# A change to a kernel

A Trainium2 kernel in Tile for eight cores. Each change is traced through the code before it is run; then its result is given, and at the end why.

## The inputs

From the reference program:

~~~python
kernel_name = 'mk_prb_d2_jaxref_r4_730af6'
~~~

The reference program's inputs, by name, type and shape, before any split over the cores:

~~~text
L0_attn_x: bfloat16 [1, 4096, 256]
L0_attn_W_q: bfloat16 [256, 256]
L0_attn_W_k: bfloat16 [256, 256]
L0_attn_W_v: bfloat16 [256, 256]
L0_attn_W_g: bfloat16 [256, 256]
L0_attn_W_o: bfloat16 [256, 256]
L0_attn_log_decay: bfloat16 [256]
L0_ffn_expert_sel: bfloat16 [16, 256]
L0_ffn_keys: bfloat16 [16, 256, 128]
L0_ffn_values: bfloat16 [16, 128, 256]
L1_attn_Wg: bfloat16 [4, 256, 256]
L1_attn_bg: bfloat16 [4, 256]
L1_attn_Wv: bfloat16 [4, 256, 256]
L1_attn_bv: bfloat16 [4, 256]
L1_attn_Wd: bfloat16 [4, 256, 256]
L1_attn_bd: bfloat16 [4, 256]
L1_attn_gate_W: bfloat16 [256, 4]
L1_ffn_gate_w: bfloat16 [8, 256]
L1_ffn_gate_b: bfloat16 [8]
L1_ffn_expert_bias: bfloat16 [8]
L1_ffn_w1: bfloat16 [8, 256, 1024]
L1_ffn_b1: bfloat16 [8, 1024]
L1_ffn_w2: bfloat16 [8, 1024, 256]
L1_ffn_b2: bfloat16 [8, 256]
~~~

## The kernel

This version passes the check below.

~~~python
from contextlib import ExitStack
import concourse.bass as bass
import concourse.tile as tile
from concourse import mybir
from concourse.libnrt import PhysicalAddress
from concourse.replica_groups import get_dma_mask_from_physical, logical_to_physical_core_id
BF = mybir.dt.bfloat16
F32 = mybir.dt.float32
F16 = mybir.dt.float16
I32 = mybir.dt.int32
A = mybir.AluOpType
ACT = mybir.ActivationFunctionType
AX = mybir.AxisListType
NT = 4
NB = 15
NS = NB * 64
PAIRS = [range(b, min(b + 2, NB)) for b in range(0, NB, 2)]
class Pinned:
    on = False
    def __init__(self, tc, engine):
        self.tc, self.engine = tc, engine
    def __getattr__(self, name):
        call = getattr(self.engine, name)
        def pinned(*args, **kw):
            ins = call(*args, **kw)
            return self.tc.keep_in_program_order(ins) if self.on else ins
        return pinned
GROUPS = [list(range(8))]
def input_shard_spec():
    return {"L0_attn_x": (None, ("core_a", "core_b", "hbm"), None)}
def kernel(tc, ins, outs):
    nc = tc.nc
    ins = {k: v[:] for k, v in ins.items()}
    out = outs[0]
    Pinned.on = False
    PE, DVE, AC = (Pinned(tc, e) for e in (nc.tensor, nc.vector, nc.scalar))
    x_in = ins["L0_attn_x"]
    pid = nc.vector.partition_id()
    with ExitStack() as st:
        cp = st.enter_context(tc.sbuf_pool(name="const", bufs=1))
        wp = st.enter_context(tc.sbuf_pool(name="work", bufs=1))
        sp = st.enter_context(tc.sbuf_pool(name="stream", bufs=3))
        zp = st.enter_context(tc.sbuf_pool(name="zs", bufs=5))
        dp = st.enter_context(tc.tile_pool(name="dram", bufs=1, space=bass.MemoryType.DRAM))
        pm = st.enter_context(tc.psum_pool(name="pm", bufs=4))
        pa = st.enter_context(tc.psum_pool(name="pa", bufs=1))
        ps = st.enter_context(tc.psum_pool(name="ps", bufs=2))
        def sb(shape, dt, name, pool=wp, tag=None):
            return pool.tile(shape, dt, name=name, tag=tag or name)
        def mm(o, l, r, start, stop):
            return PE.matmul(o, l, r, start=start, stop=stop, skip_group_check=True)
        def after(later, earlier, kind=mybir.DependencyClass.NoSync):
            tc.add_manual_dep(later.ins, earlier.ins.name, mybir.DependencyInfo(kind, mybir.DependencyReason.DATA), reason="queue order")
        x = sb([128, NT, 256], BF, "x")
        xr = x_in[0].rearrange("(j p) d -> p j d", p=128)
        nc.sync.dma_start(out=x[:, 0:2], in_=xr[:, 0:2])
        nc.scalar.dma_start(out=x[:, 2:4], in_=xr[:, 2:4])
        W5 = sb([128, 5, 2, 256], BF, "W5", cp)
        w5 = {}
        for i, n in enumerate(("q", "k", "g", "v", "o")):
            src = ins["L0_attn_W_" + n]
            w5[n] = W5[:, i]
            nc.sync.dma_start(out=w5[n], in_=src.rearrange("(o p) d -> p o d", p=128) if n == "o" else src.rearrange("(p o) d -> p o d", o=2))
        sm24 = sb([24, 256], BF, "sm24", cp)
        nc.scalar.dma_start(out=sm24[0:16, :], in_=ins["L0_ffn_expert_sel"])
        nc.scalar.dma_start(out=sm24[16:24, :], in_=ins["L1_ffn_gate_w"])
        ld = sb([128, 1], BF, "ld", cp)
        nc.scalar.dma_start(out=ld[:], in_=ins["L0_attn_log_decay"][0:1].partition_broadcast(128))
        keys = sb([128, 16, 2, 128], BF, "keys", tag="T4a")
        for q in range(2):
            nc.sync.dma_start(out=keys[:, q * 8:(q + 1) * 8], in_=ins["L0_ffn_keys"][q * 8:(q + 1) * 8].rearrange("e (p k) h -> p e k h", k=2))
        vals = sb([128, 16, 256], BF, "vals", tag="T4b")
        def load_vals(q):
            return nc.sync.dma_start(out=vals[:, q * 8:(q + 1) * 8], in_=ins["L0_ffn_values"][q * 8:(q + 1) * 8].rearrange("e h v -> h e v"))
        load_vals(0)
        ones = sb([128, 128], BF, "ones", cp)
        nc.vector.memset(ones[:], 1.0)
        mhalf = sb([128, NT], F32, "mhalf", cp)
        nc.vector.memset(mhalf[:], -0.5)
        warm = sb([128, 1], F32, "warm", cp)
        nc.scalar.activation(out=warm[:], in_=mhalf[:, 0:1], func=ACT.Sigmoid)
        pw = ps.tile([128, 4, 128], F32, name="pt")
        for i in range(8):
            mm(pw[:], ones[:], ones[:].unsqueeze(1).broadcast_to([128, 4, 128]), start=True, stop=True)
        ident = sb([128, 128], BF, "ident", cp)
        nc.gpsimd.affine_select(out=ident[:], in_=ones[:], pattern=[[1, 128]], compare_op=A.is_equal, fill=0.0, base=0, channel_multiplier=-1)
        class LN:
            def __init__(self, src, name):
                self.src = src
                self.last = None
                self.xn = sb([128, NT, 256], BF, name + "xn")
                self.xT = sb([128, 2, 512], BF, name + "xT")
                self.mv = sb([128, NT, 2], F32, name + "mv")
                self.rs = sb([128, NT], F32, name + "rs")
            def stats(self, js):
                for j in js:
                    st6 = sp.tile([128, 6], F32, name="st6")
                    bn = nc.vector.bn_stats(out=st6[:], in_=self.src[:, j])
                    if j == js[0] and self.last is not None:
                        after(bn, self.last)
                    nc.vector.bn_aggr(out=self.mv[:, j], in_=st6[:])
                s = slice(js[0], js[-1] + 1)
                self.last = nc.vector.tensor_scalar(out=self.rs[:, s], in0=self.mv[:, s, 1], scalar1=1e-5, scalar2=None, op0=A.add)
                nc.gpsimd.tensor_tensor(out=self.rs[:, s], in0=self.rs[:, s], in1=mhalf[:, s], op=A.pow)
            def norm(self, js):
                for j in js:
                    nc.vector.tensor_scalar(out=self.xn[:, j], in0=self.src[:, j], scalar1=self.mv[:, j, 0:1], scalar2=self.rs[:, j:j + 1], op0=A.subtract, op1=A.mult)
            def turn(self, js, copy):
                n = len(js)
                ptt = ps.tile([128, 2, n, 128], BF, name="pt")
                for i, j in enumerate(js):
                    for k in range(2):
                        PE.transpose(ptt[:, k, i], self.xn[:, j, k::2], ident[:])
                return copy(out=self.xT[:, :, js[0] * 128:(js[-1] + 1) * 128], in_=ptt[:].rearrange("p k j t -> p k (j t)"))
        smT = sb([128, 2, 136], BF, "smT", cp)
        pt = ps.tile([128, 2, 136], F32, name="pt")
        for k in range(2):
            mm(pt[:, k, 0:128], sm24[:, k::2], ident[0:24, 0:16].unsqueeze(1).broadcast_to([24, 8, 16]), start=(k == 0), stop=False)
            mm(pt[:, k, 128:136], sm24[:, k::2], ident[0:24, 16:24], start=False, stop=(k == 1))
        nc.scalar.copy(out=smT[:], in_=pt[:])
        Msb = sb([128, 2, 256], BF, "Msb", cp)
        pM = pm.tile([128, 2, 256], F32, name="mm")
        for d1 in range(2):
            for o in range(2):
                mm(pM[:, d1], w5["q"][:, o, d1::2], w5["k"][:, o], start=(d1 == 0 and o == 0), stop=(d1 == 1 and o == 1))
        nc.scalar.copy(out=Msb[:], in_=pM[:])
        ln1 = LN(x, "a")
        for js in ((0, 1), (2, 3)):
            ln1.stats(js)
        for js, copy in (((0, 1), nc.scalar.copy), ((2, 3), nc.vector.tensor_copy)):
            ln1.norm(js)
            last_x = ln1.turn(js, copy)
        xT = ln1.xT
        wT = {}
        for n in ("v", "g", "o"):
            t = sb([128, 2, 256], BF, "wT_" + n, cp)
            pt = pa.tile([128, 2, 256], BF, name="pt_" + n, tag="acc1" if n == "g" else "acc0")
            for o in range(2):
                for k in range(2):
                    nc.tensor.transpose(pt[:, k, o * 128:(o + 1) * 128], w5[n][:, o, k::2], ident[:])
            (nc.scalar.copy if n == "g" else nc.vector.tensor_copy)(out=t[:], in_=pt[:])
            wT[n] = t
        m01 = sb([128, 128], BF, "m01", cp)
        nc.gpsimd.affine_select(out=m01[:], in_=ones[:], pattern=[[1, 128]], compare_op=A.is_ge, fill=0.0, base=0, channel_multiplier=-1)
        nc.gpsimd.affine_select(out=m01[:], in_=m01[:], pattern=[[-32, 4], [0, 32]], compare_op=A.is_ge, fill=0.0, base=0, channel_multiplier=1)
        dec = sb([128, 1], F32, "dec", cp)
        nc.scalar.activation(out=dec[:], in_=ld[:], func=ACT.Sigmoid)
        dmask = sb([128, 128], F32, "dmask", cp)
        dstep = sb([128, 128], F32, "dstep", cp)
        ds_ = nc.vector.tensor_scalar(out=dstep[:], in0=m01[:], scalar1=dec[:], scalar2=None, op0=A.mult)
        after(ds_, last_x)
        nc.vector.tensor_tensor_scan(out=dmask[:], data0=dstep[:], data1=ident[:], initial=0.0, op0=A.mult, op1=A.add)
        U = sb([128, 128], BF, "U", cp)
        nc.gpsimd.affine_select(out=U[:], in_=ones[:], pattern=[[1, 128]], compare_op=A.is_ge, fill=0.0, base=-1, channel_multiplier=-1)
        def iota(shape, dt, name, pattern, base, cm):
            t = sb(shape, dt, name, cp)
            nc.gpsimd.iota(t[:], pattern=pattern, base=base, channel_multiplier=cm, allow_small_or_imprecise_dtypes=True)
            return t
        iot = iota([128, NS], F16, "iot", [[1, NS]], 0, 0)
        k64 = iota([128, 7], F32, "k64", [[64, 7]], 64, 0)
        e64 = iota([128, 8], F32, "e64", [[64, 8]], 0, 0)
        eb = iota([128, 8], F32, "eb", [[-64, 8]], 448, 0)
        sidx = iota([128, 8], F32, "sidx", [[128, 8]], 0, 1)
        bidx = iota([128, 8], F32, "bidx", [[1, 8]], 0, 0)
        rsel = sb([128, 8, 9], BF, "rsel", cp)
        nc.gpsimd.affine_select(out=rsel[:], in_=ones[:, 0:72].rearrange("p (r i) -> p r i", i=9), pattern=[[1, 8], [-1, 9]], compare_op=A.is_equal, fill=0.0, base=0, channel_multiplier=0)
        rev = iota([128, 8], F32, "rev", [[-1, 8]], 8, 0)
        id16 = sb([128, 128], F16, "id16", cp)
        nc.gpsimd.tensor_copy(out=id16[:], in_=ident[:])
        f8 = sb([64, 8], F32, "f8", cp)
        f8_ = nc.vector.tensor_reduce(out=f8[:], in_=ident[0:64, 0:64].rearrange("p (e f) -> p f e", e=8), axis=AX.X, op=A.add)
        e8 = sb([64, 8], F32, "e8", cp)
        e8_ = nc.vector.tensor_reduce(out=e8[:], in_=ident[0:64, 0:64].rearrange("p (e f) -> p e f", e=8), axis=AX.X, op=A.add)
        nc.vector.tensor_tensor(out=e8[:], in0=e8[:], in1=bidx[0:64], op=A.mult)
        after(f8_, ds_)
        after(e8_, f8_)
        mysel = sb([128, 9], BF, "mysel", cp)
        my_ = nc.vector.tensor_copy(out=mysel[:], in_=rsel[:].rearrange("p r i -> p (r i)")[:, bass.ds(pid * 9, 9)])
        after(my_, e8_)
        pdv = sb([64, 1], F32, "pdv", cp)
        nc.vector.tensor_reduce(out=pdv[:], in_=e8[:], axis=AX.X, op=A.add)
        b24 = sb([24, 128], BF, "b24", cp)
        for i, n in enumerate(("bg", "bv", "bd")):
            nc.gpsimd.dma_start(out=b24[i * 8:(i + 1) * 8, :], in_=ins["L1_attn_" + n].rearrange("m (h p) -> (m h) p", p=128))
        b1n = sb([128, 128], BF, "b1n", cp)
        nc.gpsimd.memset(b1n[64:128], 0.0)
        nc.gpsimd.dma_start(out=b1n[0:64], in_=ins["L1_ffn_b1"].rearrange("e (f p) -> (e f) p", p=128))
        y = sb([128, 8, 256], BF, "y")
        nc.gpsimd.memset(y[64:128, 7], 0.0)
        nc.gpsimd.dma_start(out=y[64:72, 7], in_=ins["L1_ffn_b2"])
        gW = sb([128, 2, 4], BF, "gW", cp)
        nc.gpsimd.dma_start(out=gW[:], in_=ins["L1_attn_gate_W"].rearrange("(p k) m -> p k m", k=2))
        gb = sb([128, 2, 8], BF, "gb", cp)
        nc.gpsimd.dma_start(out=gb[:, 0], in_=ins["L1_ffn_gate_b"].partition_broadcast(128))
        nc.gpsimd.dma_start(out=gb[:, 1], in_=ins["L1_ffn_expert_bias"].partition_broadcast(128))
        gbs = sb([128, 12], F32, "gbs", cp)
        nc.gpsimd.memset(gbs[:, 8:12], 0.0)
        nc.gpsimd.tensor_tensor(out=gbs[:, 0:8], in0=gb[:, 0], in1=gb[:, 1], op=A.add)
        bT = sb([128, 88], F32, "bT", cp)
        r1 = sb([128, NT, 256], F32, "r1")
        for j in range(NT):
            nc.gpsimd.tensor_scalar(out=r1[:, j], in0=x[:, j], scalar1=ln1.mv[:, j, 0:1], scalar2=ln1.rs[:, j:j + 1], op0=A.subtract, op1=A.mult)
            nc.gpsimd.tensor_tensor(out=r1[:, j], in0=r1[:, j], in1=x[:, j], op=A.add)
        selT = sb([128, 512], BF, "selT")
        p = pm.tile([128, 512], F32, name="mm")
        for k in range(2):
            mm(p[:], smT[:, k, 0:128], xT[:, k], start=(k == 0), stop=(k == 1))
        nc.scalar.activation(out=selT[:], in_=p[:], func=ACT.Sigmoid)
        wa = {}
        for n in ("Wg", "Wv", "Wd"):
            wa[n] = sb([128, 4, 2, 256], BF, "a" + n, cp)
        def load_wa(m2, names=("Wg", "Wv", "Wd")):
            return [nc.sync.dma_start(out=wa[n][:, m2 * 2:m2 * 2 + 2], in_=ins["L1_attn_" + n][m2 * 2:m2 * 2 + 2].rearrange("m (p k) e -> p m k e", k=2)) for n in names]
        selb = [sb([128, 8, 512], BF, f"selb{i}", tag=("T10", "S0")[i]) for i in range(2)]
        last_val = load_vals(1)
        def spread(es):
            return [nc.vector.stream_shuffle(out=selb[e // 8][:, e % 8].bitcast(F32), in_=selT[:].bitcast(F32), mask=[e] * 32) for e in es]
        spread(range(6))
        def after_sel(d):
            after(d, last_val)
        for d in load_wa(0) + load_wa(1):
            after_sel(d)
        w1 = sb([128, 8, 2, 1024], BF, "w1", cp)
        w2 = sb([128, 8, 8, 256], BF, "w2", cp)
        for e in range(0, 8, 2):
            after_sel(nc.sync.dma_start(out=w1[:, e:e + 2], in_=ins["L1_ffn_w1"][e:e + 2].rearrange("e (p k) f -> p e k f", k=2)))
            after_sel(nc.sync.dma_start(out=w2[:, e:e + 2], in_=ins["L1_ffn_w2"][e:e + 2].rearrange("e (f p) d -> p e f d", p=128)))
        YT = sb([128, 2, 512], BF, "YT")
        gate = sb([128, 2, 512], BF, "gate")
        for o in range(2):
            p = pm.tile([128, 512], F32, name="mm")
            for k in range(2):
                mm(p[:], Msb[:, k, o::2], xT[:, k], start=(k == 0), stop=(k == 1))
            nc.scalar.copy(out=YT[:, o], in_=p[:])
        V = sb([128, NT, 256], BF, "V")
        for j2 in range(2):
            p = pm.tile([128, 2, 256], F32, name="mm")
            for j in range(2):
                for k in range(2):
                    jj = j2 * 2 + j
                    mm(p[:, j], xT[:, k, jj * 128:(jj + 1) * 128], wT["v"][:, k], start=(j == 0 and k == 0), stop=(j == 1 and k == 1))
            nc.scalar.copy(out=V[:, j2 * 2:j2 * 2 + 2], in_=p[:])
        for o in range(2):
            p = pm.tile([128, 512], F32, name="mm")
            for k in range(2):
                mm(p[:], wT["g"][:, k, o * 128:(o + 1) * 128], xT[:, k], start=(k == 0), stop=(k == 1))
            nc.scalar.activation(out=gate[:, o], in_=p[:], func=ACT.Sigmoid)
        ST = sb([128, NT, 128], BF, "ST")
        p = pm.tile([128, NT, 128], F32, name="mm")
        for j in range(NT):
            for k in range(2):
                mm(p[:, j], xT[:, k, j * 128:(j + 1) * 128], YT[:, k, j * 128:(j + 1) * 128], start=(j == 0 and k == 0), stop=(j == NT - 1 and k == 1))
        st_ = nc.vector.tensor_tensor(out=ST[:], in0=p[:], in1=dmask[:].unsqueeze(1).broadcast_to([128, NT, 128]), op=A.mult)
        for d in spread(range(6, 8)):
            after(d, st_)
        acc = [pa.tile([128, 2, 256], F32, name=f"acc{i}") for i in range(2)]
        scT = sb([128, 16, 512], BF, "scT", tag="T2")
        x1 = sb([128, NT, 256], F32, "x1")
        ln2 = LN(x1, "b")
        xT2 = ln2.xT
        def scores(hf, groups=range(8)):
            ts = slice(hf * 256, hf * 256 + 256)
            for e2 in groups:
                p = pm.tile([128, 2, 256], F32, name="mm")
                for i in range(2):
                    for k in range(2):
                        mm(p[:, i], keys[:, e2 * 2 + i, k], xT[:, k, ts], start=(i == 0 and k == 0), stop=(i == 1 and k == 1))
                o = scT[:, e2 * 2:e2 * 2 + 2, ts]
                sl = selb[e2 // 4][:, e2 % 4 * 2:e2 % 4 * 2 + 2, ts]
                if e2 % 2 or hf == 0:
                    nc.scalar.activation(out=o, in_=p[:], func=ACT.Relu)
                    nc.vector.tensor_tensor(out=o, in0=o, in1=sl, op=A.mult)
                else:
                    nc.vector.scalar_tensor_tensor(out=o, in0=p[:], scalar=0.0, in1=sl, op0=A.max, op1=A.mult)
        def val(j):
            o_ = acc[j % 2][:, j // 2]
            for o in range(2):
                mm(o_, gO[:, o, j * 128:(j + 1) * 128], wT["o"][:, o], start=(j < 2 and o == 0), stop=False)
            for e in range(16):
                mm(o_, scT[:, e, j * 128:(j + 1) * 128], vals[:, e], start=False, stop=(e == 15))
        def resid(j):
            nc.vector.tensor_tensor(out=x1[:, j], in0=acc[j % 2][:, j // 2], in1=r1[:, j], op=A.add)
        def ln2_of(j):
            resid(j)
            ln2.stats((j,))
            ln2.norm((j,))
        scores(0, range(2))
        gO = sb([128, 2, 512], BF, "gO")
        for o in range(2):
            p = pm.tile([128, NT, 128], F32, name="mm")
            for j in range(NT):
                mm(p[:, j], V[:, j, o * 128:(o + 1) * 128], ST[:, j], start=(j == 0), stop=(j == NT - 1))
            gO_ = nc.vector.tensor_tensor(out=gO[:, o], in0=p[:].rearrange("p j t -> p (j t)"), in1=gate[:, o], op=A.mult)
        scores(0, range(2, 4))
        for d in spread(range(8, 10)):
            after(d, gO_)
        scores(0, range(4, 5))
        for d in spread(range(10, 12)):
            after(d, gO_)
        for d in spread(range(12, 16)):
            after(d, gO_)
        scores(0, range(5, 8))
        PE.on = True
        def turn(j):
            ln2.turn((j,), nc.scalar.copy)
        scores(1, range(2))
        val(0)
        ln2_of(0)
        val(1)
        ln2_of(1)
        scores(1, range(2, 8))
        turn(0)
        val(2)
        ln2_of(2)
        turn(1)
        pt = ps.tile([128, 88], BF, name="pt")
        PE.transpose(pt[:, 0:24], b24[:], ident[0:24, 0:24])
        PE.transpose(pt[:, 24:88], b1n[0:64], ident[0:64, 0:64])
        nc.scalar.copy(out=bT[:], in_=pt[:])
        val(3)
        ln2_of(3)
        turn(2)
        xn2 = ln2.xn
        hA = sb([128, 2, 8, 512], BF, "hA", tag="T2")
        hs, Ac = hA[:, 0], hA[:, 1]
        snd = sb([128, 2, 8], F32, "snd")
        rcv = sb([128, 8, 16], F32, "rcv")
        SRC = (("Wg", ACT.Sigmoid), ("Wv", ACT.Tanh), ("Wd", ACT.Sigmoid))
        Z = [None] * 8
        def gate_v(c, lo, hi):
            zg, zv, _, xs = (t[:, lo:hi] for t in Z[c])
            (nc.gpsimd if c < 4 else DVE).tensor_tensor(out=xs, in0=zg, in1=zv, op=A.mult)
        def proj(c, lo, hi, between=()):
            m, h = c // 2, c % 2
            if Z[c] is None:
                Z[c] = [zp.tile([128, 512], F32 if n == "Wd" else BF, name="z" + n, bufs=5 if n == "Wd" else 4) for n, _ in SRC] + [zp.tile([128, 512], BF, name="xs")]
            n_ = hi - lo
            fit = 512 // n_
            banks = [pm.tile([128, 512], F32, name="mm") for _ in range(0, 3, fit)]
            pz = [banks[i // fit][:, i % fit * n_:(i % fit + 1) * n_] for i in range(3)]
            for i, (n, f) in enumerate(SRC):
                first, last = i % fit == 0, i % fit == fit - 1 or i == 2
                for k in range(2):
                    mm(pz[i], wa[n][:, m, k, h * 128:(h + 1) * 128], xT2[:, k, lo:hi], start=(k == 0 and first), stop=(k == 1 and last))
                for work in between[i:i + 1]:
                    work()
            for i, (n, f) in enumerate(SRC):
                AC.activation(out=Z[c][i][:, lo:hi], in_=pz[i], func=f, bias=bT[:, i * 8 + c:i * 8 + c + 1])
            if c < 4:
                gate_v(c, lo, hi)
            a = Z[c][2][:, lo:hi]
            if c < 4:
                nc.gpsimd.tensor_scalar(out=a, in0=a, scalar1=0.998, scalar2=0.001, op0=A.mult, op1=A.add)
            else:
                AC.activation(out=a, in_=a, func=ACT.Copy, scale=0.998, bias=0.001)
        def scan_h(c, lo=0, hi=512):
            return DVE.tensor_tensor_scan(out=hs[:, c, lo:hi], data0=Z[c][2][:, lo:hi], data1=Z[c][3][:, lo:hi], initial=hs[:, c, lo - 1:lo] if lo else 0.0, op0=A.mult, op1=A.add)
        def scan_a(c):
            DVE.tensor_tensor_scan(out=Ac[:, c], data0=Z[c][2][:], data1=Z[c][2][:], initial=1.0, op0=A.mult, op1=A.bypass)
        def scan(c):
            scan_h(c)
            scan_a(c)
        def tails(c):
            return (nc.gpsimd if c < 6 else DVE).tensor_copy(out=snd[:, :, c], in_=hA[:, :, c, 511])
        def weigh(c):
            e = nc.gpsimd if c < 7 else DVE
            for i in range(2):
                e.tensor_tensor(out=hA[:, i, c], in0=hA[:, i, c], in1=combb[:, c // 2], op=A.mult)
        def add_up(c):
            nc.gpsimd.tensor_tensor(out=hs[:, c], in0=hs[:, c], in1=hs[:, c - 2], op=A.add)
        lg = sb([128, NT, 12], F32, "lg")
        def logits():
            p = pa.tile([128, NT, 12], F32, name="plg", tag="acc0")
            for j in range(NT):
                for k in range(2):
                    mm(p[:, j, 0:8], xT2[:, k, j * 128:(j + 1) * 128], smT[:, k, 128:136], start=(j == 0 and k == 0), stop=False)
                    mm(p[:, j, 8:12], xT2[:, k, j * 128:(j + 1) * 128], gW[:, k], start=False, stop=(j == NT - 1 and k == 1))
            nc.vector.tensor_tensor(out=lg[:], in0=p[:], in1=gbs[:].unsqueeze(1).broadcast_to([128, NT, 12]), op=A.add)
        proj(0, 0, 256)
        proj(1, 0, 384)
        proj(2, 0, 384, (lambda: ln2.turn((3,), nc.vector.tensor_copy), logits))
        proj(0, 256, 512)
        proj(1, 384, 512)
        def top1(v, n, name):
            mx = sb([128, NT], F32, name + "mx")
            c = sb([128, NT, n], F32, name + "c")
            m2 = sb([128, NT], F32, name + "m2")
            hot = sb([128, NT, n], BF if n == 8 else F32, name + "h")
            def b(t):
                return t[:].unsqueeze(2).broadcast_to([128, NT, n])
            nc.vector.tensor_reduce(out=mx[:], in_=v, axis=AX.X, op=A.max)
            nc.vector.tensor_tensor(out=c[:], in0=v, in1=b(mx), op=A.is_equal)
            nc.vector.tensor_tensor(out=c[:], in0=c[:], in1=rev[:, 8 - n:8].unsqueeze(1).broadcast_to([128, NT, n]), op=A.mult)
            nc.vector.tensor_reduce(out=m2[:], in_=c[:], axis=AX.X, op=A.max)
            nc.vector.tensor_tensor(out=hot[:], in0=c[:], in1=b(m2), op=A.is_equal)
            return mx, hot
        _, oh = top1(lg[:, :, 0:8], 8, "oh")
        pr = pa.tile([128, NT + 1, 8], F32, name="prk", tag="acc1")
        seq = []
        for j in range(NT):
            seq += [(j, ones, i) for i in range(j)] + [(j, U, j)]
        seq += [(NT, ones, i) for i in range(NT)]
        for n, (j, l, i) in enumerate(seq):
            mm(pr[:, j], l[:], oh[:, i], start=(n == 0), stop=(n == len(seq) - 1))
        rk = sb([128, NT + 1, 8], F32, "rk")
        nc.vector.tensor_copy(out=rk[:], in_=pr[:])
        ge = sb([128, 8, 7], F32, "ge")
        nc.vector.tensor_tensor(out=ge[:], in0=rk[:, NT].unsqueeze(2).broadcast_to([128, 8, 7]), in1=k64[:].unsqueeze(1).broadcast_to([128, 8, 7]), op=A.is_gt)
        ob = sb([128, 8], F32, "ob")
        nc.vector.tensor_reduce(out=ob[:], in_=ge[:], axis=AX.X, op=A.add)
        c0 = sb([128, 8], F32, "c0")
        nc.vector.scalar_tensor_tensor(out=c0[:], in0=ob[:], scalar=-64.0, in1=eb[:], op0=A.mult, op1=A.add)
        oi = sb([128, 8], F32, "oi")
        nc.vector.tensor_tensor_scan(out=oi[:], data0=ob[:], data1=ob[:], initial=0.0, op0=A.add, op1=A.bypass)
        ovr = sb([128, NT, 8], F32, "ovr")
        nc.vector.scalar_tensor_tensor(out=ovr[:], in0=rk[:, 0:NT], scalar=64.0, in1=oh[:], op0=A.is_ge, op1=A.mult)
        rke = sb([128, NT, 8], F32, "rke")
        nc.gpsimd.tensor_tensor(out=rke[:], in0=rk[:, 0:NT], in1=e64[:].unsqueeze(1).broadcast_to([128, NT, 8]), op=A.add)
        nc.gpsimd.tensor_tensor(out=rke[:], in0=rke[:], in1=oh[:], op=A.mult)
        le = sb([64, 7, 8], F32, "le")
        nc.vector.tensor_tensor(out=le[:], in0=oi[0:64].unsqueeze(1).broadcast_to([64, 7, 8]), in1=bidx[0:64, 0:7].unsqueeze(2).broadcast_to([64, 7, 8]), op=A.is_le)
        ef = sb([64, 7], F32, "ef")
        ef_ = nc.vector.tensor_reduce(out=ef[:], in_=le[:], axis=AX.X, op=A.add)
        eidx = sb([1, 7], I32, "eidx")
        nc.vector.tensor_scalar(out=eidx[:], in0=ef[0:1], scalar1=7.0, scalar2=None, op0=A.min)
        cst = sb([128, 8], F32, "cst")
        cst_ = nc.vector.scalar_tensor_tensor(out=cst[:], in0=oi[:], scalar=64.0, in1=c0[:], op0=A.mult, op1=A.add)
        def b8(t):
            return t[:].unsqueeze(1).broadcast_to([128, NT, 8])
        po = sb([128, NT, 8], F32, "po")
        po_ = nc.vector.tensor_tensor(out=po[:], in0=ovr[:], in1=b8(cst), op=A.mult)
        base = sb([128, NT], F32, "base")
        base_ = nc.vector.tensor_reduce(out=base[:], in_=rke[:], axis=AX.X, op=A.add)
        after(base_, po_)
        after(ef_, po_)
        pos = sb([128, NT], F32, "pos")
        nc.vector.tensor_reduce(out=pos[:], in_=po[:], axis=AX.X, op=A.add)
        nc.vector.tensor_tensor(out=pos[:], in0=pos[:], in1=base[:], op=A.add)
        cp16 = sb([128, NT, 8], F16, "cp16")
        nc.gpsimd.memset(cp16[:], 0.0)
        nc.gpsimd.tensor_copy(out=cp16[:, :, 4], in_=pos[:])
        P = []
        for j in range(NT):
            t = sb([128, NS], BF, f"P{j}", tag=("YT", "gate", "V", "gO")[j])
            last_P = nc.vector.tensor_scalar(out=t[:], in0=iot[:], scalar1=pos[:, j:j + 1], scalar2=None, op0=A.is_equal)
            P.append(t)
        W = [None] * NB
        ovb = sb([128, 7, 8], F32, "ovb")
        for e in range(8):
            W[e] = (w1[:, e], w2[:, e], bT[:, 24 + e * 8:32 + e * 8], e * 64)
        stags = ["T4a", "T4b", "S0"]
        def load_overflow(b, hold=None):
            rv = nc.sync.value_load(eidx[0:1, b:b + 1], min_val=0, max_val=7)
            if b < 3:
                sg = sb([128, 4096], BF, f"sg{b}", tag=stags[b])
                a1 = sg[:, 0:2048].rearrange("p (k f) -> p k f", k=2)
                a2 = sg[:, 2048:4096].rearrange("p (f d) -> p f d", f=8)
            else:
                a1, a2 = w1[:, b - 3], w2[:, b - 3]
            d = nc.sync.dma_start(out=a1, in_=ins["L1_ffn_w1"][bass.ds(rv, 1)].rearrange("o (p k) f -> p (o k) f", k=2))
            d2 = nc.sync.dma_start(out=a2, in_=ins["L1_ffn_w2"][bass.ds(rv, 1)].rearrange("o (f p) d -> p (o f) d", p=128))
            if hold is not None:
                after(d2, hold, mybir.DependencyClass.Sync)
            W[8 + b] = (a1, a2, ovb[:, b], 512 + b * 64)
            return d
        g4 = lg[:, :, 8:12]
        t1, h1 = top1(g4, 4, "g1")
        g4b = sb([128, NT, 4], F32, "g4b")
        nc.vector.scalar_tensor_tensor(out=g4b[:], in0=h1[:], scalar=-3e38, in1=g4, op0=A.mult, op1=A.add)
        t2, h2 = top1(g4b[:], 4, "g2")
        dlt = sb([128, NT], F32, "dlt")
        wA = sb([128, NT], F32, "wA")
        wB = sb([128, NT], F32, "wB")
        nc.vector.tensor_tensor(out=dlt[:], in0=t1[:], in1=t2[:], op=A.subtract)
        nc.scalar.activation(out=wA[:], in_=dlt[:], func=ACT.Sigmoid)
        nc.scalar.activation(out=wB[:], in_=dlt[:], func=ACT.Sigmoid, scale=-1.0)
        nc.vector.tensor_tensor(out=h1[:], in0=h1[:], in1=wA[:].unsqueeze(2).broadcast_to([128, NT, 4]), op=A.mult)
        nc.vector.tensor_tensor(out=h2[:], in0=h2[:], in1=wB[:].unsqueeze(2).broadcast_to([128, NT, 4]), op=A.mult)
        nc.vector.tensor_tensor(out=cp16[:, :, 0:4], in0=h1[:], in1=h2[:], op=A.add)
        for c, lo in ((2, 384), (3, 0)):
            proj(c, lo, 512)
        ev = [sb([128, 8, 256], BF, f"ev{j}", cp, tag=("aWg", "aWv", "aWd", "W5")[j]) for j in range(NT)]
        car = sb([128, 3, 8, 9], F32, "car")
        DVE.memset(car[:, 0:2], 0.0)
        cin = sb([128, 8], F32, "cin")
        dg = sb([128, 8, 128], BF, "dg", tag="axn")
        def open_exchange():
            return st.enter_context(tc.collective(replica_groups=GROUPS, shared_outs=[rcv[:]] + [t[:] for t in ev], sems=1 + NT))
        def carries():
            cc.remote_dma_broadcast_einops(rcv[:], snd[:].rearrange("p i c -> p (i c)"), remote_sem=cc.sems[0], repeat="R p f -> S p R f")
            cc.wait_inc(cc.sems[0], 16, acquire=[rcv[:]])
        def carry_in(fill):
            fill = iter(fill)
            for i in range(2):
                DVE.tensor_copy(out=car[:, 1 - i, :, 1:9], in_=rcv[:, :, i * 8:i * 8 + 8].rearrange("p r c -> p c r"))
            next(fill)()
            cf = [car[:, i].rearrange("p c r -> p (c r)") for i in range(3)]
            DVE.tensor_tensor_scan(out=cf[2], data0=cf[0], data1=cf[1], initial=0.0, op0=A.mult, op1=A.add)
            next(fill)()
            DVE.tensor_tensor(out=car[:, 2], in0=car[:, 2], in1=mysel[:].unsqueeze(1).broadcast_to([128, 8, 9]), op=A.mult)
            next(fill)()
            DVE.tensor_reduce(out=cin[:], in_=car[:, 2], axis=AX.X, op=A.add)
            next(fill)()
            for c in range(8):
                if c not in (2, 5, 7):
                    DVE.tensor_scalar(out=dg[:, c], in0=ident[:], scalar1=cin[:, c:c + 1], scalar2=None, op0=A.mult)
                else:
                    AC.activation(out=dg[:, c], in_=ident[:], func=ACT.Copy, scale=cin[:, c:c + 1])
        xg = [sb([128, NS], BF, f"xg{k}", tag=("x", "axT")[k]) for k in range(2)]
        def gather(lo, hi):
            for k in range(2):
                p = pm.tile([128, 512], F32, name="mm")
                for j in range(NT):
                    mm(p[:, 0:hi - lo], xn2[:, j, k::2], P[j][:, lo:hi], start=(j == 0), stop=(j == NT - 1))
                AC.copy(out=xg[k][:, lo:hi], in_=p[:, 0:hi - lo])
        def up(b, bias_on="DVE"):
            a1, a2, bias, lo = W[b]
            ph = pm.tile([128, 8, 64], F32, name="mm")
            for f in range(8):
                for k in range(2):
                    mm(ph[:, f], a1[:, k, f * 128:(f + 1) * 128], xg[k][:, lo:lo + 64], start=(f == 0 and k == 0), stop=(f == 7 and k == 1 and bias_on != "PE"))
            hT = sp.tile([128, 8, 64], BF, name="hT", bufs=6)
            if bias_on == "PE":
                mm(ph[:], b1n[:], bsel[:, b - 8].unsqueeze(2).broadcast_to([128, 8, 64]), start=False, stop=True)
                AC.activation(out=hT[:], in_=ph[:], func=ACT.Relu)
            elif bias_on == "ACT":
                for f in range(8):
                    AC.activation(out=hT[:, f], in_=ph[:, f], func=ACT.Relu, bias=bias[:, f:f + 1])
            else:
                hb = sp.tile([128, 8, 64], BF, name="hb", bufs=2)
                DVE.tensor_tensor(out=hb[:], in0=ph[:], in1=bias.unsqueeze(2).broadcast_to([128, 8, 64]), op=A.add)
                AC.activation(out=hT[:], in_=hb[:], func=ACT.Relu)
            return hT
        def down(s_, hts):
            py = ps.tile([128, 256], F32, name="pt")
            for f in range(8):
                for i, hT in enumerate(hts):
                    mm(py[i * 64:(i + 1) * 64], hT[:, f], W[PAIRS[s_][i]][1][:, f], start=(f == 0), stop=(f == 7))
            n = 64 * len(hts)
            AC.copy(out=y[0:n, s_], in_=py[0:n])
        eh = sb([64, 7], F32, "eh")
        bsel = sb([128, 7, 8], BF, "bsel")
        nc.gpsimd.memset(bsel[64:128], 0.0)
        PT = sb([128, 8, 512], BF, "PT", tag="T10")
        nc.gpsimd.memset(PT[64:128, 7], 0.0)
        combb = sb([128, 4, 512], F16, "combb", tag="r1")
        posb = sb([128, 512], F16, "posb", tag="ST")
        cpT = sb([8, 512], F16, "cpT", tag="selT")
        def comb_rows(m):
            p = pa.tile([128, NT, 128], F32, name="pcb", tag="acc0")
            for j in range(NT):
                mm(p[:, j], cp16[:, j, m:m + 1].broadcast_to([128, 128]), id16[:], start=(j == 0), stop=(j == NT - 1))
            AC.copy(out=combb[:, m], in_=p[:].rearrange("p j t -> p (j t)"))
        def token_rows():
            p = pa.tile([128, NT, 128], F32, name="pcp", tag="acc1")
            for j in range(NT):
                mm(p[0:8, j], cp16[:, j], id16[:], start=(j == 0), stop=(j == NT - 1))
            AC.copy(out=cpT[:], in_=p[0:8].rearrange("p j t -> p (j t)"))
            for m in (4, 1, 2, 3):
                d = nc.sync.dma_start(out=combb[:, m] if m < 4 else posb[:], in_=cpT[m:m + 1, :].unsqueeze(1).broadcast_to([1, 128, 512]))
            return d
        def place(s_):
            n = 64 * len(PAIRS[s_])
            DVE.tensor_scalar(out=PT[0:n, s_], in0=posb[0:n], scalar1=sidx[0:n, s_:s_ + 1], scalar2=None, op0=A.is_equal)
        def tok(j):
            return slice(j * 128, (j + 1) * 128), acc2[j % 2][:, j // 2]
        def add_hs(j, c):
            ts, o = tok(j)
            mm(o[:, c % 2 * 128:(c % 2 + 1) * 128], hs[:, c, ts], ident[:], start=False, stop=False)
        def add_carry(j, c):
            ts, o = tok(j)
            mm(o[:, c % 2 * 128:(c % 2 + 1) * 128], Ac[:, c, ts], dg[:, c], start=False, stop=False)
        def scatter(j, s_, stop=False):
            ts, o = tok(j)
            mm(o, PT[:, s_, ts], y[:, s_], start=(j < 2 and s_ == 0), stop=stop)
        def pair(s_):
            down(s_, [H[b] for b in PAIRS[s_]])
        H = {}
        Pinned.on = True
        after(scan_h(0), last_P)
        scan_a(0)
        proj(4, 0, 512)
        comb_rows(0)
        load_overflow(0)
        rows_ = token_rows()
        after(load_overflow(1), rows_)
        load_overflow(2)
        pt = ps.tile([128, 512], BF, name="pt")
        for j in range(NT):
            PE.transpose(pt[64:72, j * 128:(j + 1) * 128], oh[:, j], ident[:])
        gather(0, 512)
        tails(0)
        weigh(0)
        gather(512, NS)
        scan(1)
        tails(1)
        weigh(1)
        scan_h(2)
        H[0] = up(0, "ACT")
        DVE.tensor_scalar(out=eh[:], in0=ef[:], scalar1=pdv[:], scalar2=None, op0=A.is_equal)
        DVE.tensor_tensor(out=bsel[0:64], in0=eh[:].unsqueeze(2).broadcast_to([64, 7, 8]), in1=f8[:].unsqueeze(1).broadcast_to([64, 7, 8]), op=A.mult)
        H[1] = up(1)
        scan_a(2)
        scan_h(3)
        for s_ in range(4):
            place(s_)
        for s_ in range(4):
            c = 2 + s_
            if s_ < 3:
                proj(5 + s_, 0, 512)
            if s_ == 0:
                AC.copy(out=PT[64:72, 7], in_=pt[64:72])
            tails(c)
            weigh(c)
            add_up(c)
            if s_ < 3:
                pair(s_)
                if s_ < 2:
                    load_overflow(3 + 2 * s_)
                    if s_ == 0:
                        load_overflow(4)
                H[2 * s_ + 2] = up(2 * s_ + 2)
                H[2 * s_ + 3] = up(2 * s_ + 3)
            if s_ == 0:
                pbs = pa.tile([128, 7, 8], F32, name="pbs", tag="acc0")
                mm(pbs[:], b1n[:], bsel[:], start=True, stop=True)
                AC.copy(out=ovb[:], in_=pbs[:])
            if s_ == 3:
                H[10] = up(10, "ACT")
                H[8] = up(8)
                H[9] = up(9)
                scan_h(6)
                pair(3)
                H[11] = up(11, "ACT")
            gate_v(4 + s_, 0, 512)
            scan_a(3 + s_)
            if s_ != 2:
                scan_h(4 + s_)
        cc = open_exchange()
        acc2 = [pa.tile([128, 2, 256], F32, name=f"acc{i}") for i in range(2)]
        tails(6)
        weigh(6)
        H[12] = up(12, "ACT")
        pair(4)
        H[13] = up(13, "PE")
        scan_a(7)
        snd_ = tails(7)
        carries()
        load_overflow(6)
        pair(5)
        for s_ in range(4, 6):
            place(s_)
        H[14] = up(14)
        weigh(7)
        for s_ in range(4):
            scatter(0, s_)
        pair(6)
        for c in (6, 7):
            add_up(c)
        for j in range(2):
            for s_ in range(0 if j else 4, 6):
                scatter(j, s_)
        carry_in([lambda: place(6), lambda: place(7), lambda: None, lambda: None])
        pair(7)
        for j in range(2):
            scatter(j, 6)
        for j in range(NT):
            ts, o = tok(j)
            for s_ in range(7 if j < 2 else 0, 7):
                scatter(j, s_)
            for c in range(8):
                add_carry(j, c)
            for c in (6, 7):
                add_hs(j, c)
            scatter(j, 7, j >= 2)
            DVE.tensor_tensor(out=ev[j][:, 0], in0=o, in1=x1[:, j], op=A.add)
        outr = out[0].rearrange("(r j p) d -> j p r d", r=8, p=128)
        for arm in tc.SwitchCoreId([mybir.EngineType.Pool, mybir.EngineType.SP]):
            r = arm.logical % 8
            first = arm.logical - r
            phys = [logical_to_physical_core_id(first + q, arm.node_id_4) for q in range(8)]
            masks = [get_dma_mask_from_physical(ph, phys[0]) for ph in phys]
            if r:
                pa_ = PhysicalAddress.from_phys(phys[0], node_id=arm.node_id_4)
                for j in range(NT):
                    cc.remote_dma(ev[j][:, r], ev[j][:, 0], remote_sem=cc.sems[1 + j], pid=pa_.pnc, routing_id=pa_.rid, dma_engine_mask=masks[r])
            else:
                for j in range(NT):
                    cc.wait_inc(cc.sems[1 + j], sum(m.bit_count() for m in masks[1:]), acquire=[ev[j][:, 1:8]])
                def store(j, lo, hi):
                    nc.sync.dma_start(out=outr[j][:, lo:hi], in_=ev[j][:, lo:hi])
                store(0, 0, 1)
                for j in range(NT):
                    if j + 1 < NT:
                        store(j + 1, 0, 1)
                    store(j, 1, 8)
~~~

## The check

Each version is built for the chip and then run in the instruction-level simulator with its race detector on. The run must end, and the outputs must be finite and agree with the reference within bounds. A version can fail by a data race, a semaphore race, a deadlock, NaN or inf, wrong values, a read of memory that it has not written, or a refusal by the build. The simulator fills memory that was never written with NaN and refuses most reads of bytes that still belong to an earlier tile. Tile gives a tile its slot at its first write; tiles of one tag take their slots in the order in which the code first writes them, while other ready work may be reordered; a deadlock over slots is found when the kernel is built.

## Change 1, to the kernel above

~~~diff
--- before.py
+++ after.py
@@ -272,12 +272,14 @@
                     nc.vector.tensor_tensor(out=o, in0=o, in1=sl, op=A.mult)
                 else:
                     nc.vector.scalar_tensor_tensor(out=o, in0=p[:], scalar=0.0, in1=sl, op0=A.max, op1=A.mult)
-        def val(j):
+        def val(j, between={}):
             o_ = acc[j % 2][:, j // 2]
             for o in range(2):
                 mm(o_, gO[:, o, j * 128:(j + 1) * 128], wT["o"][:, o], start=(j < 2 and o == 0), stop=False)
             for e in range(16):
                 mm(o_, scT[:, e, j * 128:(j + 1) * 128], vals[:, e], start=False, stop=(e == 15))
+                if e in between:
+                    between[e]()
         def resid(j):
             nc.vector.tensor_tensor(out=x1[:, j], in0=acc[j % 2][:, j // 2], in1=r1[:, j], op=A.add)
         def ln2_of(j):
@@ -317,9 +319,8 @@
         PE.transpose(pt[:, 0:24], b24[:], ident[0:24, 0:24])
         PE.transpose(pt[:, 24:88], b1n[0:64], ident[0:64, 0:64])
         nc.scalar.copy(out=bT[:], in_=pt[:])
-        val(3)
+        val(3, {13: lambda: turn(2)})
         ln2_of(3)
-        turn(2)
         xn2 = ln2.xn
         hA = sb([128, 2, 8, 512], BF, "hA", tag="T2")
         hs, Ac = hA[:, 0], hA[:, 1]
@@ -376,10 +377,11 @@
                     mm(p[:, j, 0:8], xT2[:, k, j * 128:(j + 1) * 128], smT[:, k, 128:136], start=(j == 0 and k == 0), stop=False)
                     mm(p[:, j, 8:12], xT2[:, k, j * 128:(j + 1) * 128], gW[:, k], start=False, stop=(j == NT - 1 and k == 1))
             nc.vector.tensor_tensor(out=lg[:], in0=p[:], in1=gbs[:].unsqueeze(1).broadcast_to([128, NT, 12]), op=A.add)
-        proj(0, 0, 256)
+        proj(0, 0, 384)
         proj(1, 0, 384)
-        proj(2, 0, 384, (lambda: ln2.turn((3,), nc.vector.tensor_copy), logits))
-        proj(0, 256, 512)
+        ln2.turn((3,), nc.vector.tensor_copy)
+        logits()
+        proj(0, 384, 512)
         proj(1, 384, 512)
         def top1(v, n, name):
             mx = sb([128, NT], F32, name + "mx")
@@ -477,7 +479,7 @@
         nc.vector.tensor_tensor(out=h1[:], in0=h1[:], in1=wA[:].unsqueeze(2).broadcast_to([128, NT, 4]), op=A.mult)
         nc.vector.tensor_tensor(out=h2[:], in0=h2[:], in1=wB[:].unsqueeze(2).broadcast_to([128, NT, 4]), op=A.mult)
         nc.vector.tensor_tensor(out=cp16[:, :, 0:4], in0=h1[:], in1=h2[:], op=A.add)
-        for c, lo in ((2, 384), (3, 0)):
+        for c, lo in ((2, 0), (3, 0)):
             proj(c, lo, 512)
         ev = [sb([128, 8, 256], BF, f"ev{j}", cp, tag=("aWg", "aWv", "aWd", "W5")[j]) for j in range(NT)]
         car = sb([128, 3, 8, 9], F32, "car")
@@ -629,12 +631,13 @@
                 H[10] = up(10, "ACT")
                 H[8] = up(8)
                 H[9] = up(9)
+                scan_a(5)
                 scan_h(6)
                 pair(3)
                 H[11] = up(11, "ACT")
             gate_v(4 + s_, 0, 512)
-            scan_a(3 + s_)
             if s_ != 2:
+                scan_a(3 + s_)
                 scan_h(4 + s_)
         cc = open_exchange()
         acc2 = [pa.tile([128, 2, 256], F32, name=f"acc{i}") for i in range(2)]
~~~

### Trace

1. The diff, hunk by hunk.
 - `val(j, between={})` gains a dictionary of callbacks, called after the matmul for a given `e`. It touches the PE order only.
 - `val(3, {13: lambda: turn(2)})` puts `turn(2)` inside the open accumulation of `acc[1][:, 1]`. It touches a `ps` tile of tag `pt`, `xT2` columns 256:384 and `ln2.xn[:, 2]`.
 - `proj(0, 0, 384)` replaces `proj(0, 0, 256)`, and `turn((3,))` and `logits()` become plain calls. `proj(0, 384, 512)` replaces `proj(0, 256, 512)`, and the early `proj(2, 0, 384, ...)` is gone. It touches `pm` banks and the `zs` slots.
 - The loop `((2, 0), (3, 0))` now makes all of `proj(2)` at once.
 - In the pair loop, `scan_a(5)` goes into the `s_ == 3` block, and `scan_a(3 + s_)` is skipped for `s_ == 2`. It touches `Ac[:, 5]`, that is `hA[:, 1, 5]`.

2. Does a transpose in the middle of a group damage the partial sum? `val(3)` accumulates in `acc[1]`, a `pa` bank. `turn(2)` takes `ps.tile([128, 2, 1, 128])`, 512 bytes in a bank of its own. The Trainium skill's PSUM page says that a transpose of 2-byte elements clears the has_written bits of the bank it writes, as `first_mm` does. That is another bank, so the bits over `acc[1]` survive and the matmuls for e = 14 and 15 still add.

3. Are the operands of the moved `turn(2)` ready, and can the order lock? `PE.on = True` fixes PE: matmuls to e = 13, two transposes, then e = 14, 15. The transposes need `ln2.xn[:, 2]`, made by `ln2_of(2)`, which is written before `turn(1)`. Its input `acc[0][:, 1]` is complete after `val(2)`, earlier on PE. The `pt` slot is one of two; its predecessors are released by `nc.scalar.copy` for `turn(1)` and `bT`, which depend on earlier PE work. No edge leads back to e = 14. Slot order of `pt` stays the code order.

4. Shapes of the new `proj` calls. For `proj(0, 0, 384)`: `n_` = 384, `fit` = 1, `range(0, 3, 1)` gives three banks of the four in `pm`, and each `pz[i]` is columns 0:384. Each projection has start at k = 0 and stop at k = 1. For `proj(0, 384, 512)`: `n_` = 128, `fit` = 4, one bank, slices 0:128, 128:256, 256:384; `first` holds only for i = 0 and `last` for i = 2. For `proj(2, 0, 512)`: `fit` = 1, three banks. Every output fits one 2 KiB bank.

5. Is all of `xT2` written before it is read? Columns 0:384 come from `turn(0)`, `turn(1)`, `turn(2)`, all ahead. Columns 384:512 come from `ln2.turn((3,), nc.vector.tensor_copy)`, written ahead of `logits()` and `proj(0, 384, 512)`. `Z[0]` and `Z[1]` get 0:384 and 384:512, `Z[2]` gets 0:512. `logits` takes tag `acc0`, whose last reader is `resid(2)`, on DVE and ahead of it. These reads close.

6. Do the `zs` slots still go round in order? `zWg` and `zWv` have four slots, `zWd` and `xs` five. First writes go c = 0, 1, 2, 3 as before; c = 2 merely comes later, and no scan of `Z[2]` stands between the old and new place: the first is `scan_h(2)` after `Pinned.on = True`. Nothing is lost there.

7. Who writes `Ac[:, c]`, and before which reader? The first writers are `scan_a(0)`, `scan(1)`, `scan_a(2)`, the loop, and `scan_a(7)`. The loop by hand, with c = 2 + s_:
 - s_ = 0: `tails(2)`, `weigh(2)`, then `scan_a(3)`, `scan_h(4)`.
 - s_ = 1: `tails(3)`, `weigh(3)`, then `scan_a(4)`, `scan_h(5)`.
 - s_ = 2: `tails(4)`, `weigh(4)`, then no scan; `if s_ != 2:` now covers both.
 - s_ = 3: `tails(5)`, `weigh(5)`, `add_up(5)`, and only then `H[10]`, `H[8]`, `H[9]`, `scan_a(5)`, `scan_h(6)`.

8. Does `tails(5)` read `Ac[:, 5]`? Its line is `tensor_copy(out=snd[:, :, c], in_=hA[:, :, c, 511])`, over both halves of `hA`, so it reads `hA[:, 1, 5, 511]`. `weigh(5)` then runs `for i in range(2)` and reads all of `hA[:, 1, 5]` as `in0`. In the old code the s_ = 2 trip ended with `scan_a(5)`, ahead of both. Now no instruction earlier in program order writes `hA[:, 1, 5]`: `scan_h(5)` writes only `hs`, which is `hA[:, 0]`, and no memset covers it.

9. Could the scheduler rescue this by running `scan_a(5)` first? Tile takes dependencies from trace order. `tails(5)` and `weigh(5)` are traced first, so the later `scan_a(5)` must wait for them as a write after read. The wrong order is thus enforced on every schedule.

10. What do those bytes hold? `hA` has tag `T2`, shared with `scT`; both are 16 × 512 × 2 = 16384 bytes per partition, so `hA[:, 1, 5]` lies over the old `scT[:, 13]`. The read is of bytes `hA` has not written and which belong to the earlier tile. The check refuses that.

11. Behind it: had the read gone through, `snd` would carry a false decay product for channel 5, and `scan_a(5)` would then replace the weighted `Ac` by an unweighted one used in `add_carry(j, 5)`. That would be wrong values, met later.

12. Weighing: the turn in the open group, the new projection widths and the slots all close. The `scan_a(5)` move does not: `tails(5)` reads `hA[:, 1, 5, 511]` with no writer before it, on every schedule. The forecast is a refused read of another tile's bytes, ahead of any comparison of values.

Verdict before the run: it reads memory that it has not written, or goes out of bounds (chance of passing: 2 in 100).

### Result

The version read memory that it had not written, or went out of bounds.

~~~text
concourse.bass_interp.WorkerFailure: Worker process crashed during simulation: 1 (exit code 1), 2 (exit code 1), 3 (exit code 1), 4 (exit code 1), 5 (exit code 1), 6 (exit code 1), 7 (exit code 1), 8 (exit code 1)
Worker 1 raised RuntimeError: Attempt to read data for sbuf tensor hA_622 (id: 78) accessed memory that's potentially conflicting with
- scT_371 (line 49, id: 67)
(The other workers' errors are in this exception's `raised`, and on stderr.)
~~~

## Trying a fix

Steps 8 and 10 found it: the `hA_622` read is `tails(5)` on `hA[:, 1, 5, 511]`, bytes still of `scT_371` under tag `T2`. The readers `tails(5)`, `weigh(5)` must follow `scan_a(5)`; moving them keeps its new place behind `H[9]`. The other channels keep writer before reader.

~~~diff
--- before.py
+++ after.py
@@ -613,8 +613,8 @@
             if s_ == 0:
                 AC.copy(out=PT[64:72, 7], in_=pt[64:72])
-            tails(c)
-            weigh(c)
-            add_up(c)
             if s_ < 3:
+                tails(c)
+                weigh(c)
+                add_up(c)
                 pair(s_)
                 if s_ < 2:
@@ -633,4 +633,7 @@
                 H[9] = up(9)
                 scan_a(5)
+                tails(c)
+                weigh(c)
+                add_up(c)
                 scan_h(6)
                 pair(3)
~~~

For `s_ == 3`, `c` is 5, so `scan_a(5)` now writes the row before `tails(5)` and `weigh(5)` touch it, and `add_up(5)` still precedes `add_up(7)` and `carries()`. `H[10]`, `H[8]` and `H[9]` need none of the three calls, so no cycle appears. Slots and counts are unchanged. What remains is a fault hidden in the new projection order or in the transpose inside `val(3)`; both close on paper. Chance of passing: 91 in 100.

The patched version passed the check.

The run confirms that with the writer of `hA[:, 1, 5]` ahead of its readers the refused read is gone and the values agree; the patched version was not run on a chip. This cures the fault and keeps the late `scan_a(5)`. It gives up the early place of `tails(5)`, `weigh(5)` and `add_up(5)`, now written behind the two vector adds of `H[8]` and `H[9]`. The change's other hunks passed only together.

## Why change 1 failed

The deciding rule is from the check: most reads of bytes that still belong to an earlier tile, before the new tile writes them, are refused. In the passing kernel the `s_ == 2` trip ended with `scan_a(5)`, ahead of both readers in the next trip.

A chip would be harmed by the code alone (not run): stale scores would be sent as a decay product, and the late scan would overwrite the weighted `Ac`.

The trace in hindsight. Steps 7 and 8 decided it: they ran the loop by trip and found both halves of `hA` read for c = 5 with only `hs` written. Step 10's size and its overlap with `scT[:, 13]` recount correctly.

The failing run settles that the old tile is `scT`. It does not show step 9's enforced order, nor which of `tails(5)` and `weigh(5)` read first; the code settles the latter, since `weigh(5)` rewrites column 511, which `tails(5)` reads, and so has to wait for it. Step 11's second consequence, an unweighted `Ac` for channel 5, was not reached; the patched version lacks it, since `weigh(5)` there follows `scan_a(5)`. The pass agrees with steps 2 to 6, whose hunks the patched version keeps.

To carry over. When the instruction that first writes a buffer is moved, list for each index every reader and every in-place update of what it fills, including helpers that slice two halves at once, and check that each still comes after that write in the written order.
